# A change to a kernel

A Trainium2 kernel in Tile for eight cores. Each change is traced through the code before it is run; then its result is given, and at the end why.

## The inputs

From the reference program:

~~~python
kernel_name = 'mk_metaformer_d1_conv_nchw128_r4_de9199'
_drawn_inputs = setup_float32
def setup_float32(seed: int=0):
    np.random.seed(seed)
    _w = jnp.asarray
    def _rec_inputs():
        import jax
        import jax.numpy as jnp
        _gk = jax.random.key(0)
        x = -7.109e-05 + 0.9999 * jax.random.normal(jax.random.fold_in(_gk, 1), (8, 32, 64, 64), jnp.float32)
        return x
    x = _rec_inputs()
    def _L0_conv_setup():
        import jax, jax.numpy as jnp
        import numpy as np
        HEADS = 4
        DIM_HEAD = 32
        LN_EPS = 1e-05
        key = jax.random.key(0)
        k1, k2, k3 = jax.random.split(key, 3)
        B, C, T, F = (8, 32, 64, 64)
        hidden = HEADS * DIM_HEAD
        x = jax.random.normal(k1, (B, C, T, F), dtype=jnp.float32)
        w_qkv = jax.random.normal(k2, (hidden * 3, C), dtype=jnp.float32) * (1.0 / np.sqrt(C))
        b_qkv = jnp.zeros((hidden * 3,), dtype=jnp.float32)
        w_out = jax.random.normal(k3, (C, hidden), dtype=jnp.float32) * (1.0 / np.sqrt(hidden))
        b_out = jnp.zeros((C,), dtype=jnp.float32)
        g_ln = jnp.ones((C,), dtype=jnp.float32)
        return {'x': x, 'w_qkv': w_qkv, 'b_qkv': b_qkv, 'w_out': w_out, 'b_out': b_out, 'g_ln': g_ln}
    _L0_conv_all = _L0_conv_setup()
    _L0_conv_in = {k: v for k, v in _L0_conv_all.items() if k in ('w_qkv', 'b_qkv', 'w_out', 'b_out', 'g_ln')}
    del _L0_conv_all
    def _L0_ffn_setup():
        import jax, jax.numpy as jnp
        import numpy as np
        B, N, D, C, E, K = (8, 2048, 32, 32, 8, 2)
        key = jax.random.key(0)
        k0, k1, k2 = jax.random.split(key, 3)
        x = jax.random.normal(k0, (B, N, D), dtype=jnp.float32)
        router_w = jax.random.normal(k1, (D, E), dtype=jnp.float32) * 0.05
        router_b = jnp.zeros((E,), dtype=jnp.float32)
        expert_w = jax.random.normal(k2, (E, D, C), dtype=jnp.float32) * (1.0 / np.sqrt(D))
        expert_b = jnp.zeros((E, C), dtype=jnp.float32)
        return {'x': x, 'router_w': router_w, 'router_b': router_b, 'expert_w': expert_w, 'expert_b': expert_b}
    _L0_ffn_all = _L0_ffn_setup()
    _L0_ffn_in = {k: v for k, v in _L0_ffn_all.items() if k in ('router_w', 'router_b', 'expert_w', 'expert_b')}
    del _L0_ffn_all
    return {'x': x, 'L0_conv_w_qkv': _L0_conv_in['w_qkv'], 'L0_conv_b_qkv': _L0_conv_in['b_qkv'], 'L0_conv_w_out': _L0_conv_in['w_out'], 'L0_conv_b_out': _L0_conv_in['b_out'], 'L0_conv_g_ln': _L0_conv_in['g_ln'], 'L0_ffn_router_w': _L0_ffn_in['router_w'], 'L0_ffn_router_b': _L0_ffn_in['router_b'], 'L0_ffn_expert_w': _L0_ffn_in['expert_w'], 'L0_ffn_expert_b': _L0_ffn_in['expert_b']}
def setup_float32(seed=0):
    import zlib
    import numpy as np
    out = dict(_drawn_inputs(seed))
    spreads = {'L0_conv_b_qkv': (0.0, 2.0),
     'L0_conv_b_out': (0.0, 0.1),
     'L0_conv_g_ln': (1.0, 0.2),
     'L0_ffn_router_b': (0.0, 0.1),
     'L0_ffn_expert_b': (0.0, 0.1)}
    factors = {'L0_conv_w_qkv': 8.0, 'L0_conv_w_out': 8.0}
    for name, (base, spread) in spreads.items():
        noise = np.random.default_rng([zlib.crc32(name.encode()), seed]).standard_normal(out[name].shape)
        drawn = base * np.exp(spread * noise) if base else spread * noise
        out[name] = jnp.asarray(drawn.astype(out[name].dtype))
    for name, factor in factors.items():
        out[name] = (out[name] * factor).astype(out[name].dtype)
    return out
def setup_inputs():
    return {k: jnp.asarray(v).astype(jnp.bfloat16) for k, v in setup_float32(0).items()}
~~~

## The kernel

This version passes the check below.

~~~python
import numpy as np
import ml_dtypes
import concourse.bass as bass
from concourse import mybir
from concourse.libnrt import logical_to_physical_core_id, PhysicalAddress
from concourse.replica_groups import get_dma_mask_from_physical
F32 = mybir.dt.float32
F32R = mybir.dt.float32r
BF = mybir.dt.bfloat16
I32 = mybir.dt.int32
ACT = mybir.ActivationFunctionType
ALU = mybir.AluOpType
AX = mybir.AxisListType
ENG = mybir.EngineType
LN_EXP_SET = 6
NORM2_LIMIT = 160.0
def input_shard_spec():
    return {"x": (("core_a", "core_b", "hbm"), None, None, None)}
def kernel(tc, ins, outs):
    nc = tc.nc
    x_d = ins["x"]
    wqkv, bqkv = ins["L0_conv_w_qkv"], ins["L0_conv_b_qkv"]
    wout, bout, gln = ins["L0_conv_w_out"], ins["L0_conv_b_out"], ins["L0_conv_g_ln"]
    rw, rb = ins["L0_ffn_router_w"], ins["L0_ffn_router_b"]
    ew, eb = ins["L0_ffn_expert_w"], ins["L0_ffn_expert_b"]
    out = outs[0]
    p = np.arange(128)
    eye = np.eye(128)
    bdg = (p[:, None] // 32 == p[None, :] // 32).astype(np.float64)
    cen = eye - bdg / 32.0
    gm = (p[:, None] // 32 == np.arange(4)[None, :]).astype(np.float64)
    z = np.zeros((128, 44))
    for i in range(44):
        if i % 16 >= 12:
            z[:, i] = gm[:, i % 16 - 12]
    last = (p % 32 == 31).astype(np.float64)[:, None]
    sel = np.zeros((128, 4, 128))
    for t in range(4):
        for g in range(4):
            sel[32 * g + 4 * t + p // 32, t, p] = 1.0
    coef = np.ones((128, 2, 33))
    coef[:, 0, 32], coef[:, 1, 32] = 6.0 / 38.4, 0.0
    perm = ((p[:, None] % 32) * 4 + p[:, None] // 32 == p[None, :]).astype(np.float64)
    egm = (p[:, None] // 8 == np.arange(16)[None, :]).astype(np.float64)
    consts = np.concatenate([cen, bdg / 32.0, eye, gm, z, last, coef.reshape(128, 66), egm, perm], axis=1)
    NCB = consts.shape[1]
    cb_d = nc.inline_tensor(consts.astype(ml_dtypes.bfloat16), name="cst_b")
    se_d = nc.inline_tensor(sel.reshape(128, 512).astype(ml_dtypes.bfloat16), name="cst_e")
    with tc.sbuf_pool(name="per", bufs=1) as P, tc.sbuf_pool(name="wk", bufs=3) as W, \
            tc.psum_pool(name="pa", bufs=1) as PA0, tc.psum_pool(name="pb", bufs=3) as PB, \
            tc.psum_pool(name="pc", bufs=1) as PC:
        turn = []
        def PA(shape):
            turn.append(0)
            return PA0.tile(shape, F32, name="a%d" % (len(turn) % 2))
        nc.scalar.add_instruction(mybir.InstLoadActFuncSet(
            name=nc.get_next_instruction_name(), act_func_set_id=LN_EXP_SET, ins=[], outs=[]))
        wz = P.tile([128, 512], BF, name="wz")
        nc.vector.memset(wz[:], 0.0)
        xv = x_d[:, :, :, :].rearrange("b c (g t) f -> (b g) c (t f)", g=4)
        x = P.tile([128, 1024], BF, name="x")
        cb = P.tile([128, NCB], BF, name="cb")
        nc.sync.dma_start(out=x[:, 0:512], in_=xv[:, :, 0:512])
        nc.scalar.dma_start(out=cb[:], in_=cb_d[:, :])
        wb3 = P.tile([128, 3, 33], BF, name="wb3")
        nc.sync.dma_start(out=x[:, 512:1024], in_=xv[:, :, 512:1024])
        nc.scalar.dma_start(out=wb3[:, :, 0:32], in_=wqkv[:, :].rearrange("(s p) c -> p s c", s=3))
        nc.sync.dma_start(out=wb3[:, :, 32:33], in_=bqkv[:].rearrange("(s p) -> p s", s=3).unsqueeze(2))
        won = P.tile([32, 128], BF, name="won")
        nc.sync.dma_start(out=won[:], in_=wout[:, :])
        sel = P.tile([128, 4, 128], BF, name="sel")
        nc.sync.dma_start(out=sel[:].rearrange("p a b -> p (a b)"), in_=se_d[:, :])
        cenb, bdgb, ident = (cb[:, 128 * i:128 * i + 128] for i in range(3))
        gmb, zb, lastb = cb[:, 384:388], cb[:, 388:432], cb[:, 432:433]
        coef = cb[:, 433:499].rearrange("p (s c) -> p s c", s=2)
        egmb, permb = cb[:, 499:515], cb[:, 515:643]
        bog = P.tile([128, 2], BF, name="bog")
        nc.sync.dma_start(out=bog[:, 0:1], in_=bout[:].unsqueeze(0).unsqueeze(2).to_broadcast([4, 32, 1]))
        nc.sync.dma_start(out=bog[:, 1:2], in_=gln[:].unsqueeze(0).unsqueeze(2).to_broadcast([4, 32, 1]))
        rwr = P.tile([128, 8], BF, name="rwr")
        nc.sync.dma_start(out=rwr[:], in_=rw[:, :].unsqueeze(0).to_broadcast([4, 32, 8]))
        rbt = P.tile([128, 8], BF, name="rbt")
        nc.sync.dma_start(out=rbt[:], in_=rb[:].unsqueeze(0).to_broadcast([128, 8]))
        ebr = P.tile([128, 32], BF, name="ebr")
        nc.sync.dma_start(out=ebr[:], in_=eb[:, :].unsqueeze(0).to_broadcast([16, 8, 32]))
        ewr = P.tile([128, 8, 32], BF, name="ewr")
        for g in range(4):
            nc.gpsimd.dma_start(out=ewr[32 * g:32 * g + 32, :, :], in_=ew[:, :, :].rearrange("e d c -> d e c"))
        eps1 = P.tile([128, 1], F32, name="eps1")
        nc.vector.memset(eps1[:], 1e-6)
        eps2 = P.tile([128, 1], F32, name="eps2")
        nc.vector.memset(eps2[:], 1e-5)
        onec = P.tile([128, 1], BF, name="onec")
        nc.vector.memset(onec[:], 1.0)
        xt = P.tile([128, 32, 32], BF, name="xt")
        nc.gpsimd.memset(xt[:, :, 31:32], 1.0)
        order = tc.manual_schedule(engines={ENG.PE, ENG.Activation, ENG.DVE, ENG.Pool})
        order.__enter__()
        def warm(wd, n):
            for _ in range(n):
                nc.tensor.matmul(wd, wz[:, 0:128], wz[:, 0:wd.shape[-1]], start=True, stop=True)
        wd0 = PC.tile([128, 512], F32, name="pt")
        warm(wd0[:], 5)
        xl = P.tile([128, 1024], BF, name="xl")
        wT = P.tile([128, 2, 128], BF, name="wT")
        wr = P.tile([128, 2, 4, 32], BF, name="wr")
        halves = [slice(0, 512), slice(512, 1024)]
        parts = [slice(0, 256), slice(256, 512), slice(512, 1024)]
        sq = P.tile([128, 1024], BF, name="sq")
        xcs = [PB.tile([128, 512], F32, name="b") for _ in range(3)]
        vas = [PA([128, 512]) for _ in range(2)]
        lns = [P.tile([128, q.stop - q.start], F32, name="ln1%d" % q.start) for q in parts]
        rss = [P.tile([128, q.stop - q.start], F32, name="rs1%d" % q.start) for q in parts]
        def ln_1(i):
            nc.scalar.activation(lns[i][:], vas[i][:, 0:parts[i].stop - parts[i].start], ACT.Ln, bias=eps1[:, 0:1])
        def exp_1(i):
            nc.scalar.activation(rss[i][:], lns[i][:], ACT.Exp, scale=-0.5)
        def mul_1(i):
            nc.vector.tensor_tensor(xl[:, parts[i]], xcs[i][:, 0:parts[i].stop - parts[i].start], rss[i][:], ALU.mult)
        for i in range(2):
            nc.tensor.matmul(xcs[i][:, 0:256], cenb, x[:, parts[i]], start=True, stop=True)
            nc.scalar.activation(sq[:, parts[i]], xcs[i][:, 0:256], ACT.Square)
        nc.tensor.matmul(xcs[2][:], cenb, x[:, parts[2]], start=True, stop=True)
        for i in range(2):
            nc.tensor.matmul(vas[i][:, 0:256], bdgb, sq[:, parts[i]], start=True, stop=True)
        ln_1(0)
        ln_1(1)
        exp_1(0)
        exp_1(1)
        nc.vector.tensor_copy(wr[:], wb3[:, 0:2, 0:32].unsqueeze(2).to_broadcast([128, 2, 4, 32]))
        wsq = P.tile([128, 2, 33], BF, name="wsq")
        wsf = P.tile([128, 2, 33], F32, name="wsf")
        wn2 = P.tile([128, 2], F32, name="wn2")
        bad = P.tile([128, 2], BF, name="bad")
        flag = P.tile([1, 1], I32, name="flag")
        nc.gpsimd.tensor_tensor(wsq[:], wb3[:, 0:2, :], coef, ALU.mult)
        nc.gpsimd.tensor_tensor(wsf[:], wsq[:], wb3[:, 0:2, :], ALU.mult)
        tp = PC.tile([128, 288], F32, name="pt")
        for i in range(2):
            nc.tensor.matmul(tp[:, 128 * i:128 * i + 128], wr[:, i].rearrange("p g c -> p (g c)"), ident, start=True, stop=True)
        xcb = P.tile([128, 512], BF, name="xcb")
        nc.vector.tensor_copy(xcb[:], xcs[2][:])
        nc.vector.tensor_tensor(sq[:, parts[2]], xcb[:], xcb[:], ALU.mult)
        vas.append(PA([128, 512]))
        nc.tensor.matmul(tp[:, 256:288], won[:], cenb[0:32, 0:32], start=True, stop=True)
        nc.tensor.matmul(vas[2][:], bdgb, sq[:, parts[2]], start=True, stop=True)
        ln_1(2)
        exp_1(2)
        mul_1(0)
        nc.vector.tensor_copy(wT[:].rearrange("p a b -> p (a b)"), tp[:, 0:256])
        mul_1(1)
        wom = P.tile([128, 4, 32], BF, name="wom")
        nc.vector.scalar_tensor_tensor(wom[:], tp[:, 256:288].unsqueeze(1).to_broadcast([128, 4, 32]), 32.0 ** -0.5 / 4096.0,
                                       gmb.unsqueeze(2).to_broadcast([128, 4, 32]), ALU.mult, ALU.mult)
        nc.vector.reduce_sum(wn2[:], wsf[:], AX.X)
        bqf = P.tile([128, 1], F32, name="bqf")
        nc.vector.tensor_copy(bqf[:], wb3[:, 0, 32:33])
        nc.vector.tensor_scalar(bad[:], wn2[:], NORM2_LIMIT, None, ALU.is_ge)
        wqT, wkT = wT[:, 0, :], wT[:, 1, :]
        bocg = P.tile([128, 1], F32, name="bocg")
        boc = bocg[:, 0:1]
        glf = P.tile([128, 1], F32, name="glf")
        wvr = P.tile([128, 4, 32], BF, name="wvr")
        gx = P.tile([128, 4, 33], BF, name="gx")
        nc.gpsimd.tensor_copy(gx[:, :, 32:33], lastb.unsqueeze(1).to_broadcast([128, 4, 1]))
        nc.gpsimd.tensor_tensor(wvr[:, :, 0:31], wb3[:, 2, 0:31].unsqueeze(1).to_broadcast([128, 4, 31]),
                                wb3[:, 2, 31:32].unsqueeze(1).to_broadcast([128, 4, 31]), ALU.subtract)
        nc.gpsimd.tensor_copy(wvr[:, :, 31:32], wb3[:, 2, 32:33].unsqueeze(1).to_broadcast([128, 4, 1]))
        nc.gpsimd.tensor_copy(glf[:], bog[:, 1:2])
        rww = P.tile([128, 288], BF, name="rww")
        nc.gpsimd.tensor_tensor(rww[:, 0:32].rearrange("p (g e) -> p g e", g=4), rwr[:].unsqueeze(1).to_broadcast([128, 4, 8]),
                                gmb.unsqueeze(2).to_broadcast([128, 4, 8]), ALU.mult)
        nc.gpsimd.tensor_copy(rww[:, 32:288].rearrange("p (o e) -> p o e", e=8), ewr[:].rearrange("p e o -> p o e"))
        cgr = P.tile([128, 128], F32R, name="cgr")
        nc.gpsimd.tensor_scalar(cgr[:], cenb, glf[:, 0:1], None, ALU.mult)
        gmn = P.tile([128, 4], BF, name="gmn")
        nc.gpsimd.tensor_scalar(gmn[:], gmb, 1.0 / 32.0, None, ALU.mult)
        dgr = P.tile([128, 128], F32R, name="dgr")
        nc.gpsimd.tensor_scalar(dgr[:], permb, glf[:, 0:1], None, ALU.mult)
        ebd = P.tile([128, 4, 32, 4], BF, name="ebd")
        for t in range(4):
            nc.gpsimd.tensor_tensor(ebd[:, t], ebr[:].unsqueeze(2).to_broadcast([128, 32, 4]),
                                    egmb[:, 4 * t:4 * t + 4].unsqueeze(1).to_broadcast([128, 32, 4]), ALU.mult)
        cwx = P.tile([128, 288], BF, name="cwx")
        cwl = P.tile([128, 32], BF, name="cwl")
        cwt = P.tile([128, 288], F32R, name="cwt")
        qe = P.tile([128, 4, 1024], BF, name="qe")
        qn = P.tile([128, 4, 1024], BF, name="qn")
        pts = P.tile([128, 128], BF, name="pts")
        rk = P.tile([128, 1], F32, name="rk")
        mo = P.tile([128, 32], BF, name="mo")
        def grp(g):
            return slice(32 * g, 32 * g + 32)
        def q_mm(h, g2):
            qc = PA([128, 2, 512])
            for i in range(2):
                g = 2 * g2 + i
                nc.tensor.matmul(qc[:, i, :], wqT[grp(g), :], xl[grp(g), halves[h]], start=True, stop=True)
            return qc
        def q_act(h, g2, qc):
            nc.scalar.activation(qe[:, 2 * g2:2 * g2 + 2, halves[h]], qc[:], ACT.Exp, bias=bqf[:, 0:1])
        def q_exp(h, g2):
            q_act(h, g2, q_mm(h, g2))
        def q_sums(h):
            sp = PB.tile([128, 128], F32, name="b")
            for t in range(4):
                for g in range(4):
                    nc.tensor.matmul(sp[grp(g), :], zb[:, 12 - 4 * t:44 - 4 * t],
                                     qe[:, g, 512 * h + 128 * t:512 * h + 128 * t + 128], start=t == 0, stop=t == 3)
            return sp
        def q_ln(sp):
            lq = W.tile([128, 128], F32, name="lq")
            nc.scalar.activation(lq[:], sp[:], ACT.Ln)
            return lq
        def q_recip(lq):
            rq = W.tile([128, 128], BF, name="rq")
            nc.scalar.activation(rq[:], lq[:], ACT.Exp, scale=-1.0)
            return rq
        def q_spread(rq, *gs):
            rp = [PB.tile([128, 512], F32, name="b") for _ in gs]
            for t in range(4):
                for i, g in enumerate(gs):
                    nc.tensor.matmul(rp[i][:, 128 * t:128 * t + 128], sel[grp(g), t, :], rq[grp(g), :], start=True, stop=True)
            return rp
        def q_norm(h, g, rp):
            nc.vector.tensor_tensor(qn[:, g, halves[h]], rp[:], qe[:, g, halves[h]], ALU.mult)
        def k_mm(hh, g2):
            kp = PA([128, 2, 4, 128])
            for t in range(4):
                b = 128 * (4 * hh + t)
                for i in range(2):
                    g = 2 * g2 + i
                    nc.tensor.matmul(kp[:, i, t, :], xl[grp(g), b:b + 128], wkT[grp(g), :], start=True, stop=True)
            return kp
        def k_act(kp):
            ke = W.tile([128, 2, 4, 128], BF, name="ke")
            nc.scalar.activation(ke[:], kp[:], ACT.Exp)
            return ke
        def k_sums(pt, hh, g2, ke):
            for t in range(4):
                for i in range(2):
                    j = (2 * t + i) % 4
                    end = hh == 1 and g2 == 1 and t >= 2
                    nc.tensor.matmul(pt[grp(j), 0:128], xt[:, 16 * hh + 4 * t + 2 * g2 + i, :], ke[:, i, t, :], start=False, stop=end)
        def bound_pe():
            bdp = PB.tile([1, 1], F32, name="b")
            nc.tensor.matmul(bdp[:], onec[:], bad[:, 0:1], start=True, stop=False)
            nc.tensor.matmul(bdp[:], onec[:], bad[:, 1:2], start=False, stop=True)
            nc.vector.tensor_scalar(flag[:], bdp[:], 0.0, None, ALU.is_gt)
        def shifted_attention():
            wbd = P.tile([128, 2, 4, 128], BF, name="wbd")
            for i in range(2):
                nc.vector.tensor_tensor(wbd[:, i], wT[:, i].unsqueeze(1).to_broadcast([128, 4, 128]),
                                        gmb.unsqueeze(2).to_broadcast([128, 4, 128]), ALU.mult)
            wqb, wkb = (wbd[:, i].rearrange("p g m -> p (g m)") for i in range(2))
            ones = P.tile([128, 128], BF, name="ones")
            nc.vector.memset(ones[:], 1.0)
            mk8 = P.tile([128, 8], F32, name="mk8")
            for g in range(4):
                for h in range(2):
                    kc = PB.tile([128, 512], F32, name="b")
                    nc.tensor.matmul(kc[:], wbd[:, 1, g, :], xl[:, halves[h]], start=True, stop=True)
                    nc.vector.reduce_max(mk8[:, 2 * g + h:2 * g + h + 1], kc[:], AX.X)
            mk = P.tile([128, 1], BF, name="mk")
            nc.vector.reduce_max(mk[:], mk8[:], AX.X)
            mkp = PB.tile([1, 128], F32, name="b")
            nc.tensor.matmul(mkp[:], mk[:], ident, start=True, stop=True)
            nmk = P.tile([128, 128], BF, name="nmk")
            nc.vector.memset(nmk[:], 0.0)
            nc.vector.tensor_scalar(nmk[0:1, :], mkp[:], -1.0, None, ALU.mult)
            bqp = PB.tile([1, 128], BF, name="b")
            nc.tensor.transpose(bqp[:], wb3[:, 0, 32:33], ident)
            bqr = P.tile([128, 128], BF, name="bqr")
            nc.vector.memset(bqr[:], 0.0)
            nc.vector.tensor_copy(bqr[0:1, :], bqp[:])
            mq = P.tile([128, 8, 16], BF, name="mq")
            nmq = P.tile([128, 1024], BF, name="nmq")
            nc.vector.memset(nmq[:], 0.0)
            for t in range(8):
                qp = PB.tile([128, 512], F32, name="b")
                nc.tensor.matmul(qp[:], ones[:], bqr[:].unsqueeze(1).to_broadcast([128, 4, 128]), start=True, stop=False)
                nc.tensor.matmul(qp[:], xl[:, 128 * t:128 * t + 128], wqb, start=False, stop=True)
                nc.vector.reduce_max(mq[:, t, :], qp[:].rearrange("p (a d) -> p a d", d=32), AX.X)
            for h in range(2):
                mqp = PB.tile([16, 512], BF, name="b")
                for t in range(4):
                    nc.tensor.transpose(mqp[:, 128 * t:128 * t + 128], mq[:, 4 * h + t, :], ident)
                nc.vector.tensor_scalar(nmq[0:16, halves[h]], mqp[:], -1.0, None, ALU.mult)
            for h in range(2):
                for g in range(4):
                    qc = PB.tile([128, 512], F32, name="b")
                    nc.tensor.matmul(qc[:], sel[:, g, :], nmq[:, halves[h]], start=True, stop=False)
                    nc.tensor.matmul(qc[:], wbd[:, 0, g, :], xl[:, halves[h]], start=False, stop=True)
                    nc.scalar.activation(qe[:, g, halves[h]], qc[:], ACT.Exp, bias=bqf[:, 0:1])
            rf = P.tile([128, 512], F32, name="rf")
            rq = P.tile([128, 512], BF, name="rq5")
            for h in range(2):
                sp = PB.tile([128, 512], F32, name="b")
                for g in range(4):
                    nc.tensor.matmul(sp[grp(g), :], zb[:, 12:44], qe[:, g, halves[h]], start=True, stop=True)
                nc.vector.tensor_scalar(rf[:], sp[:], 0.5, None, ALU.max)
                nc.scalar.activation(rf[:], rf[:], ACT.Ln)
                nc.scalar.activation(rq[:], rf[:], ACT.Exp, scale=-1.0)
                for g in range(4):
                    rp = PB.tile([128, 512], F32, name="b")
                    nc.tensor.matmul(rp[:], sel[grp(g), 0, :], rq[grp(g), :], start=True, stop=True)
                    nc.vector.tensor_tensor(qn[:, g, halves[h]], rp[:], qe[:, g, halves[h]], ALU.mult)
            pp = PC.tile([128, 512], F32, name="pt")
            for t in range(8):
                kp = PB.tile([128, 512], F32, name="b")
                nc.tensor.matmul(kp[:], ones[:], nmk[:].unsqueeze(1).to_broadcast([128, 4, 128]), start=True, stop=False)
                nc.tensor.matmul(kp[:], xl[:, 128 * t:128 * t + 128], wkb, start=False, stop=True)
                ke = W.tile([128, 512], BF, name="kes")
                nc.scalar.activation(ke[:], kp[:], ACT.Exp)
                nc.tensor.matmul(pp[:], xt[:, 4 * t:4 * t + 4, :].rearrange("p g c -> p (g c)"), ke[:], start=t == 0, stop=t == 7)
            for j in range(4):
                nc.vector.tensor_copy(pts[grp(j), :], pp[grp(j), 128 * j:128 * j + 128])
        def m_chain(n=0):
            mp = PB.tile([128, 512], F32, name="b")
            warm(mp[:, 256:512], n)
            for h in range(4):
                nc.tensor.matmul(mp[grp(h), 0:33], pts[:, grp(h)], gx[:, h, :], start=True, stop=True)
            nc.vector.reciprocal(rk[:], mp[:, 32:33])
            nc.vector.tensor_scalar(mo[:], mp[:, 0:32], rk[:, 0:1], None, ALU.mult)
        def attention():
            pt = PC.tile([128, 512], F32, name="pt")
            def idle(n):
                for _ in range(n):
                    nc.tensor.matmul(pt[:, 256:512], wz[:, 0:128], wz[:, 0:256], start=False, stop=False)
            nc.tensor.matmul(pt[:], wz[:, 0:128], wz[:], start=True, stop=False)
            kp = k_mm(0, 0)
            ke00 = k_act(kp)
            idle(1)
            ra, rb = q_spread(rq0, 0, 1)
            q_norm(0, 0, ra)
            q_norm(0, 1, rb)
            idle(3)
            sp = q_sums(1)
            lq1 = q_ln(sp)
            kp = k_mm(0, 1)
            ke01 = k_act(kp)
            (rc,) = q_spread(rq0, 2)
            q_norm(0, 2, rc)
            idle(1)
            kp = k_mm(1, 0)
            rq1 = q_recip(lq1)
            ke10 = k_act(kp)
            (rd,) = q_spread(rq0, 3)
            q_norm(0, 3, rd)
            k_sums(pt, 0, 0, ke00)
            kp = k_mm(1, 1)
            ke11 = k_act(kp)
            ra, rb = q_spread(rq1, 0, 1)
            q_norm(1, 0, ra)
            q_norm(1, 1, rb)
            k_sums(pt, 0, 1, ke01)
            (rc,) = q_spread(rq1, 2)
            idle(1)
            q_norm(1, 2, rc)
            k_sums(pt, 1, 0, ke10)
            idle(2)
            (rd,) = q_spread(rq1, 3)
            k_sums(pt, 1, 1, ke11)
            nc.vector.tensor_copy(pts[:], pt[:, 0:128])
            q_norm(1, 3, rd)
            m_chain(4)
        wd = PA([128, 512])
        warm(wd[:, 0:256], 9)
        q_exp(0, 0)
        wd = PB.tile([128, 256], F32, name="b")
        warm(wd[:], 2)
        mul_1(2)
        gxp = PB.tile([128, 128], F32, name="b")
        nc.tensor.matmul(gxp[:], wvr[:].rearrange("p j c -> p (j c)"), wom[:].rearrange("p h c -> p (h c)"), start=True, stop=True)
        q_exp(0, 1)
        bound_pe()
        xtp = PC.tile([128, 32, 32], BF, name="pt")
        for t in range(8):
            nc.tensor.transpose(xtp[:, 4 * t:4 * t + 4, :].rearrange("p g c -> p (g c)"), xl[:, 128 * t:128 * t + 128], ident)
        nc.vector.tensor_copy(gx[:, :, 0:32], gxp[:].rearrange("p (h c) -> p h c", h=4))
        q_exp(1, 0)
        need = nc.values_load(flag[0:1, 0:1], engines=(ENG.PE, ENG.Activation, ENG.DVE), min_val=0, max_val=1)
        nc.vector.tensor_copy(xt[:, :, 0:31], xtp[:, :, 0:31])
        cwp = PB.tile([128, 512], F32, name="b")
        warm(cwp[:, 0:256], 2)
        nc.tensor.matmul(cwp[:, 0:288], cenb, rww[:], start=True, stop=True)
        nc.tensor.matmul(cwp[:, 288:289], cenb, bog[:, 0:1], start=True, stop=True)
        nc.vector.tensor_copy(cwx[:], cwp[:, 0:288])
        nc.vector.tensor_tensor(cwl[:], cwp[:, 0:32], cwx[:, 0:32], ALU.subtract)
        nc.vector.tensor_scalar(cwt[:], cwp[:, 0:288], glf[:, 0:1], None, ALU.mult)
        nc.vector.tensor_copy(bocg[:, 0:1], cwp[:, 288:289])
        qc = q_mm(1, 1)
        sp = q_sums(0)
        lq0 = q_ln(sp)
        rq0 = q_recip(lq0)
        q_act(1, 1, qc)
        with tc.If(need, preferred_fallthrough_block=False) as cmp:
            shifted_attention()
            m_chain()
        with cmp.Else():
            attention()
        tmp = P.tile([128, 1024], F32R, name="tmp")
        gT = P.tile([128, 2, 128], BF, name="gT")
        ys = P.tile([128, 8, 1024], BF, name="ys")
        zt = P.tile([128, 8, 1024], BF, name="zt")
        G = [128, 4, 4, 8]
        class Half:
            def __init__(self, h):
                self.h, self.s = h, halves[h]
            def proj(self):
                self.op = PB.tile([128, 512], F32, name="b")
                for g in range(4):
                    nc.tensor.matmul(self.op[grp(g), :], mo[:], qn[:, g, self.s], start=True, stop=True)
            def square2(self):
                self.sq2 = W.tile([128, 512], BF, name="sq2")
                nc.scalar.activation(self.sq2[:], self.op[:], ACT.Square, bias=boc)
            def var2(self):
                self.va = PA([128, 512])
                nc.tensor.matmul(self.va[:], bdgb, self.sq2[:], start=True, stop=True)
            def ln2(self):
                self.ln = W.tile([128, 512], F32, name="ln512")
                nc.scalar.activation(self.ln[:], self.va[:], ACT.Ln, bias=eps2[:, 0:1])
            def exp2(self):
                self.rs = W.tile([128, 512], F32, name="rs512")
                nc.scalar.activation(self.rs[:], self.ln[:], ACT.Exp, scale=-0.5)
            def norm2(self):
                nc.vector.scalar_tensor_tensor(tmp[:, self.s], self.op[:], boc, self.rs[:], ALU.add, ALU.mult)
            def center(self):
                self.tc = PB.tile([128, 512], F32, name="b")
                nc.tensor.matmul(self.tc[:], cenb, x[:, self.s], start=True, stop=False)
            def center_tmp(self):
                nc.tensor.matmul(self.tc[:], cgr[:], tmp[:, self.s], start=False, stop=True)
            def square3(self):
                self.sq3 = W.tile([128, 512], BF, name="sq3")
                nc.scalar.activation(self.sq3[:], self.tc[:], ACT.Square)
            def logits_x(self):
                self.lv = PB.tile([128, 4, 36], F32, name="b") if self.h else wd[:, 0:144].rearrange("p (t c) -> p t c", t=4)
                for t in range(4):
                    c = slice(512 * self.h + 128 * t, 512 * self.h + 128 * t + 128)
                    nc.tensor.matmul(self.lv[:, t, 0:32], x[:, c], cwx[:, 0:32], start=t == 0, stop=False)
                    nc.tensor.matmul(self.lv[:, t, 0:32], x[:, c], cwl[:], start=False, stop=False)
            def logits(self):
                for t in range(4):
                    c = slice(512 * self.h + 128 * t, 512 * self.h + 128 * t + 128)
                    nc.tensor.matmul(self.lv[:, t, 0:32], tmp[:, c], cwt[:, 0:32], start=False, stop=t == 3)
            def var3(self):
                for t in range(4):
                    nc.tensor.matmul(self.lv[:, t, 32:36], self.sq3[:, 128 * t:128 * t + 128], gmn[:], start=True, stop=True)
            def dev3(self):
                l3 = W.tile([128, 4, 4], F32, name="l3")
                nc.scalar.activation(l3[:], self.lv[:, :, 32:36], ACT.Ln, bias=eps2[:, 0:1])
                self.r3 = W.tile([128, 4, 4], F32, name="r3")
                nc.scalar.activation(self.r3[:], l3[:], ACT.Exp, scale=-0.5)
            def experts_x(self, u, g2):
                y = PA([128, 2, 2, 256])
                for k in range(2):
                    for i in range(2):
                        b = 512 * self.h + 128 * (2 * u + k)
                        g = grp(2 * g2 + i)
                        nc.tensor.matmul(y[:, i, k, :], x[g, b:b + 128], cwx[g, 32:288], start=k == 0, stop=False)
                return y
            def experts(self, u, g2, y=None):
                y = y or self.experts_x(u, g2)
                for k in range(2):
                    for i in range(2):
                        b = 512 * self.h + 128 * (2 * u + k)
                        g = grp(2 * g2 + i)
                        nc.tensor.matmul(y[:, i, k, :], tmp[g, b:b + 128], cwt[g, 32:288], start=False, stop=k == 1)
                return y
            def copy(self, u, g2, y, dve=False):
                k = 4 * self.h + 2 * u
                d = ys[:, k:k + 2].rearrange("p t (g c) -> p g t c", g=4)[:, 2 * g2:2 * g2 + 2]
                if dve:
                    nc.vector.tensor_copy(d, y[:])
                else:
                    nc.scalar.copy(d, y[:])
            def scores(self):
                lr = W.tile(G, F32, name="lr")
                nc.vector.tensor_tensor(lr[:], self.lv[:, :, 0:32].rearrange("p t (g e) -> p t g e", e=8),
                                        self.r3[:].unsqueeze(3).to_broadcast(G), ALU.mult)
                self.lg = W.tile(G, F32, name="lg")
                nc.vector.tensor_tensor(self.lg[:], lr[:], rbt[:].unsqueeze(1).unsqueeze(2).to_broadcast(G), ALU.add)
            def tops(self):
                self.mx = W.tile([128, 4, 4, 8], F32, name="mx")
                for t in range(4):
                    for g in range(4):
                        nc.vector.max(self.mx[:, t, g, :], self.lg[:, t, g, :])
            def shifted(self):
                m1, m2 = self.mx[:, :, :, 0:1], self.mx[:, :, :, 1:2]
                self.dd = W.tile([128, 4, 4, 9], F32, name="dd")
                nc.vector.tensor_tensor(self.dd[:, :, :, 8:9], m2, m1, ALU.subtract)
                self.d2 = W.tile(G, F32, name="d2")
                nc.gpsimd.tensor_tensor(self.d2[:], self.lg[:], m2.to_broadcast(G), ALU.subtract)
                nc.vector.tensor_tensor(self.dd[:, :, :, 0:8], self.lg[:], m1.to_broadcast(G), ALU.subtract)
            def exps(self):
                self.ex = W.tile([128, 4, 4, 9], F32, name="ex")
                nc.scalar.activation(self.ex[:], self.dd[:], ACT.Exp)
            def gates(self):
                dn = W.tile([128, 4, 4], F32, name="dn")
                nc.vector.tensor_scalar(dn[:], self.ex[:, :, :, 8], 1.0, None, ALU.add)
                em = W.tile(G, F32, name="em")
                nc.vector.scalar_tensor_tensor(em[:], self.d2[:], 0.0, self.ex[:, :, :, 0:8], ALU.is_ge, ALU.mult)
                nc.vector.reciprocal(dn[:], dn[:])
                dr = W.tile([128, 4, 4], F32, name="dr")
                nc.vector.tensor_tensor(dr[:], dn[:], self.r3[:], ALU.mult)
                self.gr = W.tile(G, BF, name="gr")
                nc.vector.tensor_tensor(self.gr[:], em[:], dr[:].unsqueeze(3).to_broadcast(G), ALU.mult)
                self.gt = W.tile(G, BF, name="gt")
                nc.gpsimd.tensor_tensor(self.gt[:], em[:], dn[:].unsqueeze(3).to_broadcast(G), ALU.mult)
            def times(self, t, eng):
                k = 4 * self.h + t
                eng.tensor_tensor(zt[:, k, :].rearrange("p (o g e) -> p g o e", g=4, e=8),
                                  ys[:, k, :].rearrange("p (g o e) -> p g o e", g=4, e=8),
                                  self.gr[:, t].unsqueeze(2).to_broadcast([128, 4, 32, 8]), ALU.mult)
            def turn_pe(self):
                self.gtp = PC.tile([128, 128], BF, name="pt")
                nc.tensor.transpose(self.gtp[:], self.gt[:].rearrange("p t g e -> p (t g e)"), ident)
            def turn_copy(self):
                nc.scalar.copy(gT[:, self.h], self.gtp[:])
        class Chunk:
            def __init__(self, s):
                self.s, self.w = s, s.stop - s.start
            def residual(self):
                self.bank = PB.tile([128, 512], F32, name="b")
                self.fp = self.bank[:, 0:self.w]
                nc.tensor.matmul(self.fp, permb, x[:, self.s], start=True, stop=False)
                nc.tensor.matmul(self.fp, dgr[:], tmp[:, self.s], start=False, stop=False)
            def idle(self, n):
                for _ in range(n):
                    nc.tensor.matmul(self.bank[:, 256:512], wz[:, 0:128], wz[:, 0:256], start=False, stop=False)
            def bias(self, last=False):
                for i in range(self.w // 128):
                    k = self.s.start // 128 + i
                    nc.tensor.matmul(self.fp[:, 128 * i:128 * i + 128], ebd[:, k % 4].rearrange("p c g -> p (c g)"), gT[:, k // 4],
                                     start=False, stop=last and i == self.w // 128 - 1)
            def add(self, i, last=False):
                k = self.s.start // 128 + i
                for e in range(8):
                    nc.tensor.matmul(self.fp[:, 128 * i:128 * i + 128], zt[:, k, :].rearrange("p (m e) -> p m e", e=8)[:, :, e],
                                     ident, start=False, stop=last and e == 7)
            def finish(self):
                f = own[:, self.s]
                nc.scalar.copy(f, self.fp)
                return f
        chunks = [slice(256 * i, 256 * i + 256) for i in range(4)]
        own = P.tile([128, 1024], BF, name="own")
        recv = [P.tile([128, 8, c.stop - c.start], BF, name="recv%d" % c.start) for c in chunks]
        A, B = Half(0), Half(1)
        C = [Chunk(c) for c in chunks]
        wd = PC.tile([128, 512], F32, name="pt")
        def idle(n, open=False):
            if not open:
                warm(wd[:, 256:512], n)
                return
            for _ in range(n):
                nc.tensor.matmul(wd[:, 256:512], wz[:, 0:128], wz[:, 0:256], start=False, stop=False)
        wd = PC.tile([128, 512], F32, name="pt")
        def idle(n, open=False):
            if not open:
                warm(wd[:, 256:512], n)
                return
            for _ in range(n):
                nc.tensor.matmul(wd[:, 256:512], wz[:, 0:128], wz[:, 0:256], start=False, stop=False)
        A.proj()
        A.square2()
        B.proj()
        B.square2()
        A.center()
        idle(2)
        A.var2()
        A.ln2()
        A.exp2()
        A.logits_x()
        idle(2, True)
        B.var2()
        B.ln2()
        B.exp2()
        idle(2, True)
        y00 = A.experts_x(0, 0)
        idle(2, True)
        y01 = A.experts_x(0, 1)
        A.norm2()
        A.center_tmp()
        A.experts(0, 0, y00)
        A.logits()
        A.square3()
        B.norm2()
        A.copy(0, 0, y00, True)
        B.center()
        A.var3()
        B.center_tmp()
        A.experts(0, 1, y01)
        A.dev3()
        B.square3()
        C[0].residual()
        B.logits_x()
        C[0].idle(2)
        B.logits()
        A.copy(0, 1, y01)
        B.var3()
        A.scores()
        B.dev3()
        y10 = A.experts(1, 0)
        C[0].idle(1)
        A.copy(1, 0, y10)
        A.tops()
        y11 = A.experts(1, 1)
        C[0].idle(4)
        A.shifted()
        A.exps()
        A.copy(1, 1, y11)
        B.scores()
        A.gates()
        A.times(1, nc.gpsimd)
        A.times(0, nc.vector)
        y00 = B.experts(0, 0)
        C[0].idle(4)
        B.copy(0, 0, y00)
        B.tops()
        B.shifted()
        A.turn_pe()
        y01 = B.experts(0, 1)
        C[0].add(0)
        B.copy(0, 1, y01)
        A.turn_copy()
        B.exps()
        A.times(2, nc.vector)
        A.times(3, nc.gpsimd)
        y10 = B.experts(1, 0)
        C[0].bias()
        B.copy(1, 0, y10)
        B.gates()
        y11 = B.experts(1, 1)
        C[0].add(1, True)
        C[1].residual()
        C[1].bias()
        fin = [C[0].finish()]
        B.copy(1, 1, y11)
        C[1].add(0)
        B.times(0, nc.vector)
        C[2].residual()
        B.times(1, nc.vector)
        B.turn_pe()
        B.turn_copy()
        C[2].add(0)
        C[1].add(1, True)
        C[2].bias()
        C[2].add(1, True)
        B.times(2, nc.vector)
        fin.append(C[1].finish())
        fin.append(C[2].finish())
        C[3].residual()
        C[3].bias()
        C[3].add(0)
        B.times(3, nc.vector)
        C[3].add(1, True)
        fin.append(C[3].finish())
        order.__exit__(None, None, None)
        pid = nc.sync.partition_id()
        with tc.collective(replica_groups=[list(range(8))], shared_outs=[r[:] for r in recv], sems=len(chunks)) as cc:
            for arm in tc.SwitchCoreId([ENG.Pool], n=128):
                rank = arm.logical % 8
                base = arm.logical - rank
                me = arm.pa.phys
                if rank:
                    to = logical_to_physical_core_id(base)
                    pa = PhysicalAddress.from_phys(to)
                    for i in range(len(chunks)):
                        cc.remote_dma(recv[i][:, rank, :], fin[i], remote_sem=cc.sems[i], pid=pa.pnc,
                                      routing_id=pa.rid, dma_engine_mask=get_dma_mask_from_physical(me, to))
                else:
                    n = sum(bin(get_dma_mask_from_physical(logical_to_physical_core_id(base + r), me)).count("1")
                            for r in range(1, 8))
                    cc.wait_entry_barrier(synchronizes=[r[:] for r in recv])
                    for i in range(len(chunks)):
                        cc.wait_inc(cc.sems[i], n, acquire=[recv[i][:]])
        ov = out[:, :, :, :].rearrange("b c t f -> b (c t f)").rearrange("b (p j) -> p b j", p=128)
        with tc.If(pid == 0):
            for i, s in enumerate(chunks):
                if i == len(chunks) - 1:
                    nc.sync.dma_start(out=ov[:, 0, 512:1024], in_=own[:, 512:1024])
                nc.sync.dma_start(out=ov[:, 1:8, s], in_=recv[i][:, 1:8, :])
                if i == 1:
                    nc.sync.dma_start(out=ov[:, 0, 0:512], in_=own[:, 0:512])
~~~

## The check

Each version is built for the chip and then run in the instruction-level simulator with its race detector on. The run must end, and the outputs must be finite and agree with the reference within bounds. A version can fail by a data race, a semaphore race, a deadlock, NaN or inf, wrong values, a read of memory that it has not written, or a refusal by the build. The simulator fills memory that was never written with NaN and refuses most reads of bytes that still belong to an earlier tile. Tile gives a tile its slot at its first write; tiles of one tag take their slots in the order in which the code first writes them, while other ready work may be reordered; a deadlock over slots is found when the kernel is built. The race detector takes semaphore waits and drains, with what follows from them, as order. Queue order serves between TensorE's matmuls and transposes, except in the row-tile case below; on another engine it does not order a compute instruction's write after an earlier compute instruction's read, whatever the distance. It also counts as data races, when nothing orders them, two engines on one PSUM bank and 32-partition quadrant, reads included; two matmuls from different row tiles of one tiling mode into one bank and quadrant; and two Pool instructions in which different Q7 cores both read or both write the same 16 partitions, the cores being counted from each operand's start partition. A wait on an engine's compute instruction covers its earlier compute instructions. Most reads of SBUF or PSUM bytes last written under another tensor's name are refused, padding included.

## Change 1, to the kernel above

~~~diff
--- before.py
+++ after.py
@@ -480,9 +480,10 @@
                                         self.r3[:].unsqueeze(3).to_broadcast(G), ALU.mult)
                 self.lg = W.tile(G, F32, name="lg")
                 nc.vector.tensor_tensor(self.lg[:], lr[:], rbt[:].unsqueeze(1).unsqueeze(2).to_broadcast(G), ALU.add)
-            def tops(self):
-                self.mx = W.tile([128, 4, 4, 8], F32, name="mx")
-                for t in range(4):
+            def tops(self, ts=range(4)):
+                if 0 in ts:
+                    self.mx = W.tile([128, 4, 4, 8], F32, name="mx")
+                for t in ts:
                     for g in range(4):
                         nc.vector.max(self.mx[:, t, g, :], self.lg[:, t, g, :])
             def shifted(self):
@@ -605,55 +606,56 @@
         A.copy(1, 0, y10)
         A.tops()
         y11 = A.experts(1, 1)
-        C[0].idle(4)
+        C[1].residual()
+        C[0].idle(2)
         A.shifted()
         A.exps()
         A.copy(1, 1, y11)
         B.scores()
+        B.tops(range(2))
         A.gates()
         A.times(1, nc.gpsimd)
         A.times(0, nc.vector)
         y00 = B.experts(0, 0)
-        C[0].idle(4)
+        C[2].residual()
         B.copy(0, 0, y00)
-        B.tops()
+        B.tops(range(2, 4))
         B.shifted()
+        y01 = B.experts(0, 1)
+        C[0].idle(2)
+        B.copy(0, 1, y01)
         A.turn_pe()
-        y01 = B.experts(0, 1)
+        y10 = B.experts(1, 0)
         C[0].add(0)
-        B.copy(0, 1, y01)
+        B.exps()
         A.turn_copy()
-        B.exps()
         A.times(2, nc.vector)
-        A.times(3, nc.gpsimd)
-        y10 = B.experts(1, 0)
-        C[0].bias()
         B.copy(1, 0, y10)
         B.gates()
         y11 = B.experts(1, 1)
+        C[0].bias()
         C[0].add(1, True)
-        C[1].residual()
         C[1].bias()
+        C[1].add(0)
         fin = [C[0].finish()]
+        A.times(3, nc.vector)
         B.copy(1, 1, y11)
-        C[1].add(0)
+        B.times(2, nc.gpsimd)
+        C[3].residual()
         B.times(0, nc.vector)
-        C[2].residual()
-        B.times(1, nc.vector)
         B.turn_pe()
         B.turn_copy()
+        C[1].add(1, True)
+        B.times(1, nc.vector)
+        C[2].bias()
         C[2].add(0)
-        C[1].add(1, True)
-        C[2].bias()
+        fin.append(C[1].finish())
+        B.times(3, nc.vector)
         C[2].add(1, True)
-        B.times(2, nc.vector)
-        fin.append(C[1].finish())
+        C[3].bias()
         fin.append(C[2].finish())
-        C[3].residual()
-        C[3].bias()
-        C[3].add(0)
-        B.times(3, nc.vector)
-        C[3].add(1, True)
+        C[3].add(1)
+        C[3].add(0, True)
         fin.append(C[3].finish())
         order.__exit__(None, None, None)
         pid = nc.sync.partition_id()
~~~

### Trace

1. Hunks in the diff's order.
 - `tops` gains `ts=range(4)` and creates `self.mx` (pool W, tag "mx") only when 0 is in `ts`.
 - `C[1].residual()` moves up to follow A's `y11`, and the idle count there goes from 4 to 2 (PB tag "b", C[0] bank).
 - `B.tops(range(2))` goes in ahead of `A.gates()`, with `B.tops(range(2, 4))` later.
 - `C[2].residual()` replaces an idle after `B.experts(0, 0)`.
 - `A.turn_pe`, `A.turn_copy`, `B.exps`, B's `y01`/`y10` and `C[0].bias` are permuted (PC tag "pt", `gT`, PA tags a0/a1).
 - `A.times(3)` moves to DVE and `B.times(2)` to Pool (`zt`, `ys`, `gr`).
 - `C[3].residual` moves before `B.turn_pe`.
 - The remaining adds, biases and finishes are reordered, and C[3] ends with `add(1)` then `add(0, True)`.

2. `tops`. Does every column of B's `mx` get written before it is read? The first call has ts = 0, 1, so the tile is created and `mx[:, 0..1, g, :]` is written for g = 0..3. The second call has ts = 2, 3, and `0 in ts` is false, so the same `self.mx` takes t = 2, 3. `B.shifted()` follows both. A still uses the default, 0..3. Tag "mx" sees two tiles in three slots. `B.scores()`, which makes `lg`, comes before the first half. Nothing is left unwritten.

3. PB slots, three for tag "b". The first writes from `A.proj` on run: A.op, B.op, A.tc, B.tc, C0, B.lv, C1, C2, C3.
 - B.tc takes A.op's slot. A.op's last reader is `A.norm2`, written before `B.center()`.
 - C0 takes B.op's, after `B.norm2`.
 - B.lv takes A.tc's, after `A.square3`.
 - C1 takes B.tc's. Its last reader, `B.square3()`, comes before `C[0].residual()`, far earlier than the new place.
 - At C2 the live tiles are C0, B.lv and C1. Is B.lv finished? Its readers are `B.dev3` (`lv[:, :, 32:36]`) and `B.scores` (`lv[:, :, 0:32]`). `B.scores()` stands before `B.tops(range(2))` and so before `C[2].residual()`, so that slot can be released.
 - At C3 the live tiles are C0, C1 and C2. `fin = [C[0].finish()]` stands before `C[3].residual()`, so C0's slot comes free.
 No first write waits on an instruction written after it.

4. Could the fixed per-engine order still close a cycle? `manual_schedule` covers PE, Activation, DVE and Pool, and each wait found points to an instruction earlier in the text. For C3, PE waits on the ACT finish of C0. That finish waits on `C[0].add(1, True)`, earlier on PE, and ACT ahead of it holds `B.copy(1, 0, y10)`, whose matmuls are also earlier. A dependency that always points backwards in one common text order cannot form a cycle.

5. PA slots. The calls to `PA` keep their count and sequence: A y10, A y11, B y00, B y01, B y10, B y11, so the a0/a1 parity is unchanged. B y00 needs `A.copy(1, 0)`, B y01 needs `A.copy(1, 1)`, B y10 needs `B.copy(0, 0)`, and B y11 needs `B.copy(0, 1)`. In the new text `B.copy(0, 1, y01)` stands before `A.turn_pe()` and y11 comes later. Every copy precedes its reuse.

6. PC, one slot. The later `wd` holds A.lv; its last reader, `A.scores`, is early, and the remaining idles write C[0]'s own bank. `A.turn_pe` then `A.turn_copy`, followed later by `B.turn_pe` then `B.turn_copy`, keep write-then-read pairs. `gT[:, 0]` is written by `A.turn_copy` before `C[0].bias()` (k = 0, 1) and `C[1].bias()` (k = 2, 3). `gT[:, 1]` is written by `B.turn_copy` before `C[2].bias()` (k = 4, 5) and `C[3].bias()` (k = 6, 7). `A.turn_pe` reads A's `gt`, made in `A.gates` ahead of it.

7. `zt` by k, writer then reader:
 - k = 0: `A.times(0, nc.vector)`, then `C[0].add(0)`.
 - k = 1: `A.times(1, nc.gpsimd)`, then `C[0].add(1, True)`.
 - k = 2: `A.times(2, nc.vector)`, then `C[1].add(0)`; the writer precedes B's y10 copy.
 - k = 3: `A.times(3, nc.vector)` sits after C[0]'s finish, and `C[1].add(1, True)` after `B.turn_copy`.
 - k = 4: `B.times(0)`, then `C[2].add(0)`.
 - k = 5: `B.times(1)` sits after `C[1].add(1, True)`, and `C[2].add(1, True)` follows `B.times(3)`.
 - k = 6: `B.times(2, nc.gpsimd)`, then `C[3].add(0, True)`.
 - k = 7: `B.times(3)`, then `C[3].add(1)`.
 All eight are written first.

8. Inputs of the moved multiplies. `B.times(2)` reads `ys[:, 6]`, filled by `B.copy(1, 0)` and `B.copy(1, 1)`; the latter is the line just above it. `B.times(0)` needs the u = 0 copies, both done earlier. `gr` has three slots and two tiles, so A's is intact for the late `A.times(3)`. Pool operands are `zt`, `ys` and `gr`, all SBUF, so the Trainium skill's PSUM page, which bars GpSimd from PSUM, is kept. Every operand starts at partition 0, so each Q7 core stays on its own 16 partitions against neighbouring Pool work.

9. Accumulation flags. The PSUM page says a first matmul clears the bits of its whole 2 KiB bank on the quadrants written, and two groups open at once in the same bank and quadrant cannot both use `first_mm`. Do the early residuals share one? C0, C1, C2 and B.lv are separate PB tiles of 128 × 512 fp32, one bank each; C3 takes C0's bank only after its finish. Within each chunk the order is `start=True` over columns 0..255 first, then only `start=False` adds. Idles on C0 write columns 256..511 with zero operands, outside `fp`, and all three C0 idles come after `C[0].residual()` and before its finish.

10. C[3]'s swapped end. `add(1)` gives columns 128..255 with stop unset, then `add(0, True)` stops on columns 0..127. Could the missing stop harm the read? The PSUM page says the last flag has no effect on the hardware and allows a synchronised read mid-group. The other chunks' final stop likewise sits on a matmul that writes just one 128-column half, so the finish is as well formed with the halves exchanged. Sums are complete: residual twice, bias twice, 16 expert matmuls.

11. Row tiles and banks between engines. Experts use 32-row operands, but for each i the bank belongs to one g, and the chunks write other banks with 128 rows. DVE and ACT readers of `y` and `lv` remain tracked by Tile through the tiles. The early residuals read `dgr`, `permb`, `x` and `tmp`; `B.norm2()` has written `tmp[:, 512:1024]` before C2 and C3, and `A.norm2()` the first half before C1.

12. Outputs. `fin` is appended in order C0, C1, C2, C3, matching `cc.remote_dma(recv[i][:, rank, :], fin[i], ...)`. No semaphore, buffer shape or tag count changes.

13. Weighing. The riskiest new access is `C[2].residual()` claiming a PB slot while C0 and C1 are open; `B.scores()`, the last reader of B.lv, written above it, closes it. Next is `C[3].residual()`, closed by `fin = [C[0].finish()]`. No fault was found, so the forecast is that the version passes.

Verdict before the run: it passes the check (chance of passing: 93 in 100).

### Result

The version passed the check.

## Why change 1 passed

A near version read memory that it had not written, or went out of bounds:

~~~text
concourse.bass_interp.WorkerFailure: Worker process crashed during simulation: 1 (exit code 1), 2 (exit code 1), 3 (exit code 1), 4 (exit code 1), 5 (exit code 1), 6 (exit code 1), 7 (exit code 1), 8 (exit code 1)
Worker 1 raised RuntimeError: Attempt to read data for sbuf tensor ys_720 (id: 84) accessed memory that's partially uninitialized
(The other workers' errors are in this exception's `raised`, and on stderr.)
~~~

From that version to this one:

~~~diff
--- before.py
+++ after.py
@@ -633,5 +633,4 @@
         B.copy(1, 0, y10)
         B.gates()
-        B.times(2, nc.gpsimd)
         y11 = B.experts(1, 1)
         C[0].bias()
@@ -642,4 +641,5 @@
         A.times(3, nc.vector)
         B.copy(1, 1, y11)
+        B.times(2, nc.gpsimd)
         C[3].residual()
         B.times(0, nc.vector)
~~~

The place that could most easily have broken is the move of `B.times(2, ...)` to Pool. `times` reads all of `ys[:, k, :]`; for B with t = 2, k = 4*1 + 2 = 6. That row is filled in two parts: `copy(u, g2)` writes `ys[:, k:k + 2]` for only the two groups `2 * g2:2 * g2 + 2`. So `B.copy(1, 0, y10)` fills columns 0..511 of rows 6 and 7, and `B.copy(1, 1, y11)` fills columns 512..1023. In this version `B.times(2, nc.gpsimd)` follows `B.copy(1, 1, y11)`, so Tile sees writer before reader and makes Pool wait for the ACT copy.

The near version's only difference is that line's place: after `B.gates()`, before `B.copy(1, 1, y11)`. Its read then traced with half of row 6 not yet written, and nothing could make it wait for a write that comes later in the text. The run stopped with `ys_720` "partially uninitialized". The message names the tensor but not the instruction; the two-hunk difference pins it.

The deciding rule comes from the code and the message: the multiply must be written after both copies of its row.

On a chip. No chip run of this version is shown, and a pass in the simulator leaves that open.

The trace in hindsight. Step 8 decided it: `ys[:, 6]` needs both u = 1 copies, "the latter is the line just above it". The near version confirms that this order matters. Step 13 ranked the `C[2].residual()` slot as riskier; the pass settles that slot order for the build and the simulator.

Two false details, both in step 9. "separate PB tiles of 128 × 512 fp32" is wrong for B.lv, which is `PB.tile([128, 4, 36], ...)`, 144 fp32 columns; it still occupies a padded bank. Nor do the four tiles have four banks: PB has `bufs=3`, and C2 takes the slot of B.lv after `B.scores()`, as step 3 says. "all three C0 idles" is wrong: the new text has four calls, `C[0].idle(2)`, `C[0].idle(1)`, `C[0].idle(2)`, `C[0].idle(2)`, all between C0's residual and finish. Neither changes the conclusion.

To carry over. When a reordering moves a consumer of a tile that several copies fill in parts, compute which row and columns each copy writes and check that every one of them that the consumer reads is written in the text before the consumer.
